# A change to a kernel

A Trainium2 kernel in raw Bass. Each change is traced through the code before it is run; then its result is given, and at the end why.

## The inputs

From the reference program:

~~~python
kernel_name = 'mk_prb_d1_jaxref_r8_79e585'
~~~

The reference program's inputs, by name, type and shape:

~~~text
L0_attn_X: float32 [2, 1024, 128]
L0_attn_Wq: float32 [16, 128, 128]
L0_attn_bq: float32 [16, 128]
L0_attn_Wk: float32 [16, 128, 128]
L0_attn_bk: float32 [16, 128]
L0_attn_Wv: float32 [16, 128, 64]
L0_attn_bv: float32 [16, 64]
L0_attn_Wo: float32 [1024, 128]
L0_attn_bo: float32 [128]
L0_attn_gamma: float32 [128]
L0_attn_beta: float32 [128]
L0_attn_lam: float32 []
L0_ffn_alpha: float32 []
L0_ffn_w_gate: float32 [128, 8]
L0_ffn_b_gate: float32 [8]
L0_ffn_W1m: float32 [128, 512]
L0_ffn_b1m: float32 [512]
L0_ffn_W2m: float32 [512, 128]
L0_ffn_b2m: float32 [128]
L0_ffn_W1e: float32 [8, 128, 512]
L0_ffn_b1e: float32 [8, 512]
L0_ffn_W2e: float32 [8, 512, 128]
L0_ffn_b2e: float32 [8, 128]
~~~

## The kernel

This version passes the check below. Parts that the changes do not touch are left out, as marked.

~~~python
from contextlib import ExitStack
import concourse.bass as bass
from concourse import mybir
F32 = mybir.dt.float32
F32R = mybir.dt.float32r
U32 = mybir.dt.uint32
ALU = mybir.AluOpType
ACT = mybir.ActivationFunctionType
AX = mybir.AxisListType
P = 128
B, S, E = 2, 1024, 128
H, D = 16, 64
TOK = B * S
NT = TOK // P
TB = S // P
IT = B * H
STEPS = IT * TB
QB = 4
KC = S // P
HID, NEXP, TOPK = 512, 8, 2
HC = HID // P
SETS = 1 + B * TOPK
LAG = 3
BANK = 512
UNITS = B * (1 + TOPK) * HC
SET_MAIN = 5 + B
SET_STEPS = SET_MAIN + 1 + 2 * (SETS - 1) + B + 2 * B + (SETS - 1)
COEF_AT, BIAS_AT, SUM_AT, ADD_AT = 20, (21, 22, 25, 26), (28, 29), (33, 36, 41, 44)
W2_AT = (49, 50, 52, 53, 57, 58, 60, 61)
OUT_LAG = 4
SQRT_AT = 5
BODY = 2 * TB
PROJ_AT = (2, 6)
SPLIT_W_AT = 7
W_COLS = 5 * D
LN_EPS = 1e-5
OUT_SCALE = 0.2
QK_SCALE = 0.125
def build(nc, X, Wq, bq, Wk, bk, Wv, bv, Wo, bo, gamma, beta, lam,
          alpha, w_gate, b_gate, W1m, b1m, W2m, b2m, W1e, b1e, W2e, b2e, out):
    v_scratch = nc.dram_tensor("v_scratch", (NT, P, H * D), F32, kind="Internal").ap()
    gate_scratch = nc.dram_tensor("gate_scratch", (1, B * TOPK), F32, kind="Internal").ap()
    with ExitStack() as ctx:
        def sb(name, cols, dt=F32):
            return ctx.enter_context(nc.sbuf_tensor(name, [P, cols], dt))
        def sem(name):
            return ctx.enter_context(nc.semaphore(name))
        x_all = sb("x_all", NT * E)
# ... lines 49 to 60 left out
        v_h = sb("v_h", 2 * KC * D)
        p_mix = sb("p_mix", 4 * S)
        o_t = sb("o_t", 2 * BANK)
        ident = sb("ident", P)
        w1_raw = sb("w1_raw", SETS * HID)
        w2 = sb("w2", SETS * HC * E)
        wqk_raw = sb("wqk_raw", W_COLS)
        wqk_hi = sb("wqk_hi", W_COLS, F32R)
        wqk_lo = sb("wqk_lo", W_COLS, F32R)
        qk_bias = sb("qk_bias", 6 * H)
        bq_in, bk_in, bkx_in = (qk_bias[:, i * H:(i + 1) * H] for i in range(3))
        bias_of = qk_bias[:, 3 * H:6 * H]
        b1_col = sb("b1_col", SETS * HC)
        b2_bc = sb("b2_bc", SETS * E)
        gb_bc = sb("gb_bc", 3 * E)
# ... lines 76 to 99 left out
        zero, eighth = small[:, 242:243], small[:, 243:244]
# ... lines 101 to 113 left out
        ps = ctx.enter_context(nc.psum_tensor("ps", [P, 8 * BANK], F32))
        slot = [ps[:, i * S:(i + 1) * S] for i in range(3)]
# ... lines 116 to 122 left out
        xn_ready, xt_ps, xt_hi, xt_lo = sem("xn_ready"), sem("xt_ps"), sem("xt_hi"), sem("xt_lo")
        wv_split, v_mm, v_evac = sem("wv_split"), sem("v_mm"), sem("v_evac")
        v_stored = [sem(f"v_stored{i}") for i in range(TB)]
        route, route_mm, route_act = sem("route"), sem("route_mm"), sem("route_act")
        gates_out, gates_in, set_step = sem("gates_out"), sem("gates_in"), sem("set_step")
        bias_table, bias_ready = sem("bias_table"), sem("bias_ready")
        w_loaded, w_split, proj_mm = sem("w_loaded"), sem("w_split"), sem("proj_mm")
        hi_done, lo_done, q_crossed = sem("hi_done"), sem("lo_done"), sem("q_crossed")
        v_loaded = [sem(f"v_loaded{i}") for i in range(2)]
        s_ready, max_done, exp_done = sem("s_ready"), sem("max_done"), sem("exp_done")
        recip_done = sem("recip_done")
        scaled, mix_done = sem("scaled"), sem("mix_done")
        pt_ready, pt_evac = sem("pt_ready"), sem("pt_evac")
        pv_done, o_evac, y_mm, y_evac = sem("pv_done"), sem("o_evac"), sem("y_mm"), sem("y_evac")
# ... lines 137 to 139 left out
        stored = sem("stored")
        def after(eng, s, count):
            if not isinstance(count, int) or count > 0:
                eng.wait_ge(s, count)
        def now(g, k, lag=0):
            return not isinstance(g, int) or 0 <= g * BODY + k - lag < STEPS
        def attention(eng, step, lag, beside=None):
            for k in range(BODY):
                step(0, k)
            with eng.Fori(1, STEPS // BODY - 1) as g:
                for k in range(BODY):
                    step(g, k)
            for k in range(BODY):
                step(STEPS // BODY - 1, k)
            for k in range(lag):
                step(STEPS // BODY, k)
                if beside:
                    beside(k)
        TILES = []
        for k in range(BODY):
            TILES += [(k, 0), (k, 1)] + [(k, "proj")] * (k % TB in PROJ_AT)
        SLOT = {tile: n % 3 for n, tile in enumerate(TILES)}
        assert len(TILES) % 3 == 0
        def slot_free(g, tile):
            n = TILES.index(tile) - 3
            g, (k, what) = (g, TILES[n]) if n >= 0 else (g - 1, TILES[n])
            if isinstance(g, int) and (g < 0 or (what == "proj" and not now(g, k, -TB))):
                return None
            if what == "proj":
                return lo_done, 2 * (2 * g + k // TB) + 3 + PROJ_AT.index(k % TB)
            return exp_done, 2 * (g * BODY + k) + what + 1
        def xt_bank(i):
            bank = (6, 7, 2, 3)[i]
            return ps[:, bank * BANK:(bank + 1) * BANK]
        block = ctx.enter_context(nc.Block())
        @block.sync
        def _(sp):
            xv = X.rearrange("b (t p) e -> p (b t) e", p=P)
            half_b = TB // 2
            for part in range(2):
                t = slice(part * half_b, (part + 1) * half_b)
                sp.dma_start(x3[:, t, :], xv[:, t, :]).then_inc(x_loaded[part], 16)
            sp.dma_start(x3[:, TB:NT, :], xv[:, TB:NT, :]).then_inc(x_loaded[2], 16)
            sp.dma_start(wv_raw.rearrange("p (h d) -> p h d", h=H), Wv.rearrange("h e d -> e h d"))\
# ... lines 184 to 190 left out
            def load_set(s_, w1, b1, w2_, b2, loaded):
                sp.dma_start(w1r3[:, s_, :], w1).then_inc(loaded, 16)
                sp.dma_start(w24[:, s_, :, :], w2_.rearrange("(c p) e -> p c e", p=P)).then_inc(loaded, 16)
                sp.dma_start(b1_col[:, s_ * HC:(s_ + 1) * HC], b1).then_inc(loaded, 16)
                sp.dma_start(b2_bc[:, s_ * E:(s_ + 1) * E], b2.partition_broadcast(P)).then_inc(loaded, 16)
            sp.wait_ge(wv_split, 2)
            load_set(0, W1m, b1m, W2m, b2m, main_loaded)
            def cross_q(par):
                cols = slice(par * S, (par + 1) * S)
                for part, crossed in ((q_hi, qx_hi), (q_lo, qx_lo)):
                    for half in range(2):
                        sp.dma_start(crossed[half * D:(half + 1) * D, cols].bitcast(F32),
                                     part[(1 - half) * D:(2 - half) * D, cols].bitcast(F32)).then_inc(q_crossed, 16)
            def load_v(b, h, par):
                sp.dma_start(v_h[:, par * KC * D:(par + 1) * KC * D].rearrange("p (c d) -> p c d", d=D),
                             v_scratch.rearrange("(b c) p (h d) -> b h p c d", b=B, d=D)
                             [bass.ds(b, 1), bass.ds(h, 1), :, :, :].rearrange("o u p c d -> (o u p) c d"))\
                    .then_inc(v_loaded[par], 16)
            def load_w(h):
                for col, src, cols in ((0, Wk, P), (P, Wk, D), (P + D, Wq, P)):
                    sp.dma_start(wqk_raw[:, col:col + cols],
                                 src[bass.ds(h, 1), :, 0:cols].rearrange("o e c -> (o e) c")).then_inc(w_loaded, 16)
            sp.wait_ge(lo_done, 1)
            cross_q(0)
            sp.wait_ge(w_split, 3)
            load_w(1)
            for i in range(NT):
                sp.wait_ge(v_evac, 2 * i + 2)
                sp.dma_start(v_scratch[i, :, :], v_st[:, i % TB, :]).then_inc(v_stored[i % TB], 16)
            sp.wait_ge(w_split, 6)
            load_w(2)
            sp.wait_ge(route, 14)
            sp.dma_start(gate_scratch.rearrange("o (b k) -> (o b) k", b=B), gate_w).then_inc(gates_out, 16)
            for b in range(B):
                for c in range(TOPK):
                    e = sp.value_load(top_idx[b:b + 1, c:c + 1], min_val=0, max_val=NEXP - 1)
                    load_set(1 + TOPK * b + c, W1e[bass.ds(e, 1), :, :].rearrange("o a n -> (o a) n"),
# ... lines 228 to 230 left out
            sp.wait_ge(gates_out, 16)
            sp.dma_start(gates, gate_scratch.rearrange("o n -> (o n)").partition_broadcast(P))\
                .then_inc(gates_in, 16)
            for v in v_stored:
                sp.wait_ge(v, 16 * B)
            load_v(0, 0, 0)
            def prepare(b, n, par):
                h, next_h = n - b * H, (n + 2) % H if isinstance(n, int) else n + 2 - b * H
                sp.wait_ge(lo_done, 2 * n + 1)
                cross_q(par)
                after(sp, pv_done, 2 * n - 2)
                load_v(b, h, par)
                if isinstance(n, int) and n + 2 >= IT:
                    return
                sp.wait_ge(w_split, 3 * n + 6)
                load_w(next_h)
            prepare(0, 1, 1)
            for b in range(B):
                with sp.Fori(b * H // 2 + (b == 0), (b + 1) * H // 2 - 1) as g:
                    for par in range(2):
                        prepare(b, 2 * g + par, par)
                for par in range(2):
                    prepare(b, (b + 1) * H - 2 + par, par)
            ov = out.rearrange("b (t p) e -> p (b t) e", p=P)
            for i in range(NT // 4):
                sp.wait_ge(f_out, i + 1)
                sp.dma_start(ov[:, 4 * i:4 * i + 4, :], y3[:, 4 * i:4 * i + 4, :]).then_inc(stored, 16)
            sp.wait_ge(stored, 16 * NT // 4)
        @block.gpsimd
        def _(pool):
# ... lines 261 to 265 left out
            pool.dma_start(bg_bc, b_gate.partition_broadcast(B)).then_inc(small_loaded, 16)
            pool.dma_start(lam_in, lam.partition_broadcast(P)).then_inc(small_loaded, 16)
            pool.dma_start(al_in, alpha.partition_broadcast(P)).then_inc(small_loaded, 16)
            pool.memset(zero, 0.0).then_inc(id_ready, 1)
            pool.memset(eighth, QK_SCALE).then_inc(id_ready, 1)
            def split_w(n):
                pool.wait_ge(w_loaded, 48 * (n + 1))
                pool.tensor_tensor(wqk_raw[:, 3 * D:], wqk_raw[:, 3 * D:], eighth.to_broadcast([P, P]), ALU.mult)\
                    .then_inc(w_split, 1)
                after(pool, proj_mm, 2 * n)
                pool.wait_ge(w_split, 3 * n + 1)
                pool.tensor_tensor(wqk_hi[:, :], wqk_raw[:, :], zero.to_broadcast([P, W_COLS]), ALU.subtract)\
                    .then_inc(w_split, 1)
                pool.wait_ge(w_split, 3 * n + 2)
                pool.tensor_tensor(wqk_lo[:, :], wqk_raw[:, :], wqk_hi[:, :].bitcast(F32), ALU.subtract)\
                    .then_inc(w_split, 1)
            def start_y():
                pool.wait_ge(rows_loaded, 64)
                pool.tensor_copy(y3, gb_bc[:, 2 * E:3 * E].unsqueeze(1).to_broadcast([P, NT, E]))\
                    .then_inc(y_started, 1)
            bias = b2_bc[:, :].rearrange("p (s e) -> p s e", s=SETS)
            def set_main():
                pool.wait_ge(route, 14)
                pool.tensor_copy(coef[:, 0:1], a_mix).then_inc(set_step, 1)
                pool.tensor_scalar(gb_bc[:, 0:2 * E], gb_bc[:, 0:2 * E], OUT_SCALE, None, ALU.mult)\
                    .then_inc(set_step, 1)
                pool.wait_ge(main_loaded, 64)
                pool.wait_ge(set_step, 1)
                pool.tensor_scalar(bias[:, 0, :], bias[:, 0, :], coef[:, 0:1], None, ALU.mult).then_inc(set_step, 1)
                pool.tensor_scalar(w2[:, 0:HC * E], w2[:, 0:HC * E], coef[:, 0:1], None, ALU.mult)\
                    .then_inc(set_step, 1)
                pool.wait_ge(set_step, 3)
                pool.tensor_tensor(bias[:, 0, :], bias[:, 0, :], gb_bc[:, E:2 * E], ALU.add).then_inc(set_step, 1)
                pool.wait_ge(set_step, 5)
                pool.wait_ge(xn_ready, 2 * B)
                for b in range(B):
                    add_row(bias[:, 0, :], b * TB, (b + 1) * TB)
            def add_row(row, t0, t1):
                xb = x3[:, t0:t1, :]
                pool.tensor_tensor(xb, xb, row.unsqueeze(1).to_broadcast([P, t1 - t0, E]), ALU.add)\
                    .then_inc(set_step, 1)
            def set_expert(n):
                if n == COEF_AT:
                    pool.wait_ge(gates_in, 16)
                    pool.wait_ge(experts_loaded, 64 * (SETS - 1))
                    pool.wait_ge(route, 14)
                    pool.tensor_scalar(coef[:, 1:SETS], gates, a_rest, None, ALU.mult).then_inc(set_step, 1)
                if n in BIAS_AT:
                    s_ = 1 + BIAS_AT.index(n)
                    pool.wait_ge(set_step, SET_MAIN + 1)
                    pool.tensor_scalar(bias[:, s_, :], bias[:, s_, :], coef[:, s_:s_ + 1], None, ALU.mult)\
                        .then_inc(set_step, 1)
                if n in SUM_AT:
                    first = 1 + TOPK * SUM_AT.index(n)
                    pool.wait_ge(set_step, SET_MAIN + SETS)
                    pool.tensor_tensor(bias[:, first, :], bias[:, first, :], bias[:, first + 1, :], ALU.add)\
                        .then_inc(set_step, 1)
                if n in ADD_AT:
                    part = ADD_AT.index(n)
                    pool.wait_ge(set_step, SET_MAIN + SETS + B)
                    add_row(bias[:, 1 + TOPK * (part // 2), :], part * TB // 2, (part + 1) * TB // 2)
                if n in W2_AT:
                    part = W2_AT.index(n)
                    cols = slice((2 + part) * HC * E // 2, (3 + part) * HC * E // 2)
                    s_ = 1 + part // 2
                    pool.tensor_scalar(w2[:, cols], w2[:, cols], coef[:, s_:s_ + 1], None, ALU.mult)\
                        .then_inc(set_step, 1)
            pool.wait_ge(id_ready, 4)
            pool.wait_ge(w_loaded, 48)
            pool.tensor_tensor(wqk_raw[:, 3 * D:], wqk_raw[:, 3 * D:], eighth.to_broadcast([P, P]), ALU.mult)\
                .then_inc(w_split, 1)
            pool.wait_ge(w_split, 2)
            pool.tensor_tensor(wqk_lo[:, :], wqk_raw[:, :], wqk_hi[:, :].bitcast(F32), ALU.subtract)\
                .then_inc(w_split, 1)
            pool.wait_ge(wv_split, 1)
            pool.tensor_tensor(wv_lo, wv_raw, wv_hi.bitcast(F32), ALU.subtract).then_inc(wv_split, 1)
            start_y()
            split_w(1)
            set_main()
            def step(g, k):
                n, km = g * BODY + k, (k - 1) % BODY
                if now(g, k, 1):
                    e1 = p_mix[:, km % 4 * S:(km % 4 + 1) * S]
                    e2 = e2_buf[:, km % 4 * S:(km % 4 + 1) * S]
                    pool.wait_ge(recip_done, 2 * n)
                    pool.tensor_scalar(e2, e2, l_inv[:, 2 * km + 1:2 * km + 2], l1_neg[:, km % 4:km % 4 + 1],
                                       ALU.mult, ALU.mult).then_inc(scaled, 1)
                    pool.wait_ge(scaled, n)
                    pool.tensor_tensor(e1, e1, e2, ALU.add).then_inc(mix_done, 1)
                if k % TB == SPLIT_W_AT and now(g, k, -2 * TB):
                    split_w(g * 2 + k // TB + 2)
                set_expert(n)
                s_ = k - TB - 1
                if isinstance(g, int) and g == STEPS // BODY - 1 and 0 <= s_ < SETS:
                    pool.wait_ge(s_ready, 2 * TB * (IT - 1))
                    pool.tensor_tensor(w1_hi[s_], w1r3[:, s_, :], zero.to_broadcast([P, HID]), ALU.subtract)\
                        .then_inc(w1_split, 1)
                    pool.wait_ge(w1_split, 2 * s_ + 1)
                    pool.tensor_tensor(w1_lo[s_], w1r3[:, s_, :], w1_hi[s_].bitcast(F32), ALU.subtract)\
                        .then_inc(w1_split, 1)
# ... lines 366 to 368 left out
        def _(pe):
            pe.wait_ge(id_ready, 2)
            def turn_x(b):
                for i in range(b * TB, (b + 1) * TB):
                    if i % 4 == 0:
                        pe.wait_ge(xn_ready, i // 4 + 1)
                    mm = pe.transpose(xt_bank(i // 4)[:, i % 4 * P:(i % 4 + 1) * P], p_mix[:, i * E:(i + 1) * E],
                                      ident[:, :])
                    if i % 4 == 3:
                        mm.then_inc(xt_ps, 1)
            def proj(n, w, into):
                t0 = n // H * S
                pe.wait_ge(w_split, 3 * n + 3)
                for j, (wt, a) in enumerate(((wqk_hi, xT_hi), (wqk_lo, xT_hi), (wqk_hi, xT_lo))):
                    for half in range(2):
                        if isinstance(n, int) and n == 0 and j != 1:
                            pe.wait_ge((xt_hi, xt_hi, xt_lo)[j], half + 1)
                        col = half * D if w else 3 * D
                        mm = pe.matmul(into[:, half * BANK:(half + 1) * BANK], wt[:, col:col + P],
                                       a[:, bass.ds(t0 + half * BANK, BANK)], start=j == 0, stop=j == 2)
                mm.then_inc(proj_mm, 1)
            turn_x(0)
            proj(0, 0, slot[0])
            proj(0, 1, slot[2])
            turn_x(1)
            pe.wait_ge(wv_split, 2)
            for i in range(NT):
                for hv in range(2):
                    u = 2 * i + hv
                    bank = 4 + (u + 2) % 4
# ... lines 399 to 408 left out
                    for j, (a, w) in enumerate(((xT_hi, wv_hi), (xT_lo, wv_hi), (xT_hi, wv_lo))):
                        mm = pe.matmul(ps[:, bank * BANK:(bank + 1) * BANK], a[:, i * P:(i + 1) * P],
                                       w[:, hv * BANK:(hv + 1) * BANK], start=j == 0, stop=j == 2)
                    mm.then_inc(v_mm, 1)
            pe.wait_ge(v_evac, 2 * NT)
            def scores(g, k, s):
# ... lines 415 to 419 left out
                for t, (a, ax, b) in enumerate(((q_hi, qx_hi, k_hi), (q_lo, qx_lo, k_hi), (q_hi, qx_hi, k_lo))):
                    for half in range(2):
                        r = (s + half) % 2
                        rows = slice(r * D, (r + 1) * D)
                        mm = pe.matmul(slot[SLOT[tile]][:, half * BANK:(half + 1) * BANK],
                                       (ax if half else a)[rows, q0:q0 + P],
                                       b[rows, k0 + half * BANK:k0 + (half + 1) * BANK], start=t == 0, stop=t == 2)
                mm.then_inc(s_ready, 1)
            def turn(g, k, half):
                n = g * BODY + k - LAG
                if half == 0:
                    pe.wait_ge(mix_done, n + 1)
                after(pe, pt_evac, 2 * n + half)
                pe.nop(nofuse=True)
                rows = slice(half * D, (half + 1) * D)
                for c in range(KC):
                    col = (k - LAG) % 4 * S + c * P
                    mm = pe.transpose(pt_ps[:, c * D:(c + 1) * D], p_mix[rows, col:col + P], ident[rows, rows])
                mm.then_inc(pt_ready, 1)
            def pv(g, kb, c0):
                blk = g * (BODY // QB) + kb
                if c0 == 0:
# ... lines 442 to 450 left out
                if c0 == KC - 2:
                    mm.then_inc(pv_done, 1)
            def out_proj(g, kb):
                head = (g * 2 + kb // 2 - 1) % H
                pe.wait_ge(o_evac, g * (BODY // QB) + kb - 1)
                for t in range(QB):
                    col = (kb % 2) * BANK + t * P
                    mm = pe.matmul(o_ps[:, t * E:(t + 1) * E], o_t[:, col:col + P],
                                   wo_dup[:, bass.ds(head * E, E)], start=True, stop=True, skip_group_check=True)
                mm.then_inc(y_mm, 1)
            def step(g, k):
                kb, j = divmod(k, QB)
                if now(g, k):
                    if k % TB == 0:
                        pe.wait_ge(lo_done, 2 * (g * 2 + k // TB) + 2)
                        pe.wait_ge(q_crossed, 64 * (g * 2 + k // TB + 1))
                    scores(g, k, 0)
                    if j != 2:
                        scores(g, k, 1)
                if now(g, k, LAG):
                    turn(g, k, 0)
                if j == 2 and now(g, k):
                    scores(g, k, 1)
                back = 1 if j == 3 else 2
                if j in (3, 0) and now(g, k - j, back * QB):
                    pv(g, kb - back, 0 if j == 3 else 4)
                    pv(g, kb - back, 2 if j == 3 else 6)
                if j == 1 and now(g, k - j, 2 * QB):
                    out_proj(g, kb)
                if k % TB in PROJ_AT and now(g, k, -TB):
                    free = slot_free(g, (k, "proj"))
                    if free:
                        pe.wait_ge(*free)
                    proj(g * 2 + k // TB + 1, PROJ_AT.index(k % TB), slot[SLOT[k, "proj"]])
                if now(g, k, LAG):
                    turn(g, k, 1)
            def hidden_mm(u):
                b, i = divmod(u, (1 + TOPK) * HC)
                f, c = divmod(i, HC)
                set_ = 0 if f == 0 else TOPK * b + f
                after(pe, h_done, u - 2)
                for j, (w, a) in enumerate(((w1_hi, xT_hi), (w1_lo, xT_hi), (w1_hi, xT_lo))):
                    for half in range(2):
                        t0 = b * S + half * BANK
                        mm = pe.matmul(slot[u % 3][:, half * BANK:(half + 1) * BANK],
                                       w[set_][:, c * P:(c + 1) * P],
                                       a[:, t0:t0 + BANK], start=j == 0, stop=j == 2)
                mm.then_inc(h_mm, 1)
            def output_mm(u):
                b, i = divmod(u, (1 + TOPK) * HC)
# ... lines 501 to 504 left out
                for t in range(TB):
                    out_ps = ps[:, 6 * BANK + t * E:6 * BANK + (t + 1) * E]
                    mm = pe.matmul(out_ps, hidden[u % 4][:, t * P:(t + 1) * P],
                                   w24[:, 0 if f == 0 else TOPK * b + f, c, :],
                                   start=i == 0 and t % 4 == 0, stop=i == (1 + TOPK) * HC - 1,
                                   skip_group_check=True)
                mm.then_inc(out_mm, 1)
            def start_hidden(k):
                if k == 1:
                    pe.wait_ge(exp_done, 2 * STEPS)
                    pe.wait_ge(w1_split, 2 * SETS)
                if 1 <= k <= OUT_LAG:
                    hidden_mm(k - 1)
# ... lines 518 to 527 left out
                    pe.wait_ge(set_step, SET_STEPS)
                if u >= OUT_LAG:
                    output_mm(u - OUT_LAG)
        @block.scalar
        def _(act):
            for col, src, cols in ((P + D, Wq, P), (0, Wk, P), (P, Wk, D)):
                act.dma_start(wqk_raw[:, col:col + cols], src[0, :, 0:cols]).then_inc(w_loaded, 16)
            act.dma_start(bq_in, bq).then_inc(bias_loaded, 16)
            act.dma_start(bk_in, bk).then_inc(bias_loaded, 16)
            for half in range(2):
                act.dma_start(bkx_in[half * D:(half + 1) * D, :], bk[(1 - half) * D:(2 - half) * D, :])\
                    .then_inc(bias_loaded, 16)
            def high_x(i):
                act.wait_ge(xt_ps, i + 1)
                act.activation(xT_hi[:, i * BANK:(i + 1) * BANK], xt_bank(i), ACT.Copy,
                               accum_out=rowsum[:, i:i + 1]).then_inc(xt_hi, 1)
            def sqrt_var(b):
                act.wait_ge(ln_step, 7 * b + 3)
                act.activation(std_x[:, b * TB:(b + 1) * TB], var_x[:, b * TB:(b + 1) * TB], ACT.Sqrt)\
                    .then_inc(sqrt_done, 1)
            sqrt_var(0)
            act.wait_ge(w_split, 1)
            act.activation(wqk_hi[:, :], wqk_raw[:, :], ACT.Copy).then_inc(w_split, 1)
            high_x(0)
            high_x(1)
            act.wait_ge(wv_loaded, 16)
            act.activation(wv_hi, wv_raw, ACT.Copy).then_inc(wv_split, 1)
            sqrt_var(1)
            act.wait_ge(bias_loaded, 64)
            bias3 = bias_of.rearrange("p (h w) -> p h w", w=3)
            act.mul(bias3[:, :, 0], bq_in, QK_SCALE).then_inc(bias_table, 1)
            act.activation(bias3[:, :, 1], bk_in, ACT.Copy).then_inc(bias_table, 1)
            act.activation(bias3[:, :, 2], bkx_in, ACT.Copy).then_inc(bias_table, 1)
            act.wait_ge(bias_table, 3)
            def next_bias(n, par):
                act.activation(bias_now[par], bias_of[:, bass.ds(n % H * 3, 3)], ACT.Copy).then_inc(bias_ready, 1)
            def high_part(n, par, w, tile):
                act.wait_ge(bias_ready, n + 1)
                act.wait_ge(proj_mm, 2 * n + 1 + w)
                if w == 0:
                    act.activation(q_hi[:, par * S:(par + 1) * S], tile, ACT.Identity, bias=bias_now[par][:, 0:1],
                                   scale=1.0).then_inc(hi_done, 1)
                else:
                    for half in range(2):
                        hi = act.activation(k_hi[:, par * S + half * BANK:par * S + (half + 1) * BANK],
                                            tile[:, half * BANK:(half + 1) * BANK], ACT.Identity,
                                            bias=bias_now[par][:, 1 + half:2 + half], scale=1.0)
                    hi.then_inc(hi_done, 1)
            next_bias(0, 0)
            high_part(0, 0, 0, slot[0])
# ... lines 578 to 582 left out
            def exps(g, k, s):
                n = g * BODY + k
                act.wait_ge(max_done, 2 * n + s + 1)
                if s == 0:
                    after(act, pt_ready, 2 * (n - 3))
                else:
                    after(act, mix_done, n - 3)
                m, l = (k % 2) * 2 + s, (k % 4) * 2 + s
                act.activation((p_mix, e2_buf)[s][:, k % 4 * S:(k % 4 + 1) * S], slot[SLOT[k, s]], ACT.Exp,
                               bias=neg_max[:, m:m + 1], scale=1.0, accum_out=l_sum[:, l:l + 1])\
                    .then_inc(exp_done, 1)
            def evac_pt(g, k, half):
                kb, j = divmod(k - LAG, QB)
                if half == 0 and isinstance(g, int) and g * BODY + k == LAG:
                    for v in v_stored:
                        act.wait_ge(v, 16 * B)
                if half == 0 and j == 0:
                    after(act, pv_done, g * (BODY // QB) + kb - 1)
                act.wait_ge(pt_ready, 2 * (g * BODY + k - LAG) + half + 1)
                act.activation(pt4[:, kb % 2, :, j * P + half * D:j * P + (half + 1) * D],
                               pt_ps.rearrange("p (c q) -> p c q", c=KC), ACT.Copy).then_inc(pt_evac, 1)
            def step(g, k):
                p = k - 1
                if p % TB in PROJ_AT and now(g, p, -TB):
                    high_part(g * 2 + p // TB + 1, (p // TB + 1) % 2, PROJ_AT.index(p % TB),
                              slot[SLOT[p, "proj"]])
                if now(g, k, LAG):
                    evac_pt(g, k, 0)
                if now(g, k):
                    exps(g, k, 0)
                if k % TB in PROJ_AT and now(g, k):
                    exps(g, k, 1)
                if now(g, k, LAG):
                    evac_pt(g, k, 1)
                if k % TB not in PROJ_AT and now(g, k):
                    exps(g, k, 1)
                n, par = g * 2 + k // TB + 1, (k // TB + 1) % 2
                if k % TB == 0 and now(g, k, -TB):
                    next_bias(n, par)
            def gelu(u):
                if u == SQRT_AT:
                    act.wait_ge(lny, 10)
                    act.activation(std_x, var_x, ACT.Sqrt).then_inc(lny_sqrt, 1)
                b, i = divmod(u, (1 + TOPK) * HC)
                f, c = divmod(i, HC)
                col = (0 if f == 0 else TOPK * b + f) * HC + c
                act.wait_ge(h_mm, u + 1)
                after(act, out_mm, u - 3)
                act.activation(hidden[u % 4], slot[u % 3], ACT.Gelu_apprx_tanh, bias=b1_col[:, col:col + 1],
                               scale=1.0).then_inc(h_done, 1)
            def start_gelu(k):
                if k == 2:
                    act.wait_ge(set_step, SET_STEPS)
                if 2 <= k <= 4:
                    gelu(k - 2)
# ... lines 638 to 641 left out
        def _(dve):
# ... lines 643 to 645 left out
            def inv_std(t, s, base):
                dve.reciprocal(rstd_x[:, t], std_x[:, t]).then_inc(s, 1)
                dve.wait_ge(s, base + 1)
                dve.tensor_tensor(tmp_x[:, t], rstd_x[:, t], rstd_x[:, t], ALU.mult).then_inc(s, 1)
                dve.wait_ge(s, base + 2)
                dve.scalar_tensor_tensor(out=tmp_x[:, t], in0=tmp_x[:, t], scalar=-0.5, in1=var_x[:, t],
                                         op0=ALU.mult, op1=ALU.mult).then_inc(s, 1)
                dve.wait_ge(s, base + 3)
                dve.scalar_tensor_tensor(out=rstd_x[:, t], in0=tmp_x[:, t], scalar=1.5, in1=rstd_x[:, t],
                                         op0=ALU.add, op1=ALU.mult).then_inc(s, 1)
            def low_x(i):
                dve.wait_ge(xt_hi, i + 1)
                dve.tensor_tensor(xT_lo[:, i * BANK:(i + 1) * BANK], xt_bank(i),
                                  xT_hi[:, i * BANK:(i + 1) * BANK].bitcast(F32), ALU.subtract).then_inc(xt_lo, 1)
            def stats(t0, t1):
                for t in range(t0, t1):
                    last = dve.bn_stats(parts[:, t, :], x3[:, t, :])
                return last
            def moments_of(b):
                dve.wait_ge(ln_step, 7 * b + 1)
                for t in range(b * TB, (b + 1) * TB):
                    last = dve.bn_aggr(moments[:, t, :], parts[:, t, :])
                last.then_inc(ln_step, 1)
                dve.wait_ge(ln_step, 7 * b + 2)
                dve.tensor_scalar(var_x[:, b * TB:(b + 1) * TB], moments[:, b * TB:(b + 1) * TB, 1],
                                  LN_EPS, None, ALU.add).then_inc(ln_step, 1)
            def normalise(b):
                dve.wait_ge(sqrt_done, b + 1)
                inv_std(slice(b * TB, (b + 1) * TB), ln_step, 7 * b + 3)
                dve.wait_ge(ln_step, 7 * b + 7)
                for t in range(b * TB, (b + 1) * TB):
                    norm = dve.tensor_scalar(xn3[:, t, :], x3[:, t, :], moments[:, t, 0:1], rstd_x[:, t:t + 1],
                                             ALU.subtract, ALU.mult)
                    if t % 4 == 3:
                        norm.then_inc(xn_ready, 1)
# ... lines 681 to 692 left out
            normalise(1)
            def low_part(n, par, w, tile):
                dve.wait_ge(hi_done, 2 * n + 1 + w)
                if w == 0:
# ... lines 697 to 700 left out
                else:
                    for half in range(2):
                        cols = slice(par * S + half * BANK, par * S + (half + 1) * BANK)
                        lo = dve.scalar_tensor_tensor(out=k_lo[:, cols], in0=tile[:, half * BANK:(half + 1) * BANK],
                                                      scalar=bias_now[par][:, 1 + half:2 + half],
                                                      in1=k_hi[:, cols].bitcast(F32), op0=ALU.add, op1=ALU.subtract)
                    lo.then_inc(lo_done, 1)
            def evac_v(first, end):
                for u in range(first, end):
                    i, hv = divmod(u, 2)
                    bank = 4 + (u + 2) % 4
                    dve.wait_ge(v_mm, u + 1)
                    if hv == 0:
                        after(dve, v_stored[i % TB], 16 * (i // TB))
                    dve.tensor_tensor(v_st[:, i % TB, hv * BANK:(hv + 1) * BANK],
                                      ps[:, bank * BANK:(bank + 1) * BANK],
                                      bv_bc[:, hv * BANK:(hv + 1) * BANK], ALU.add).then_inc(v_evac, 1)
# ... lines 718 to 722 left out
            dve.wait_ge(route, 1)
            dve.tensor_scalar(mean_tok, mean_tok, 1.0 / S, None, ALU.mult).then_inc(route, 1)
            dve.wait_ge(rows_loaded, 64)
            evac_v(0, 12)
# ... lines 727 to 734 left out
            dve.wait_ge(route, 6)
            dve.tensor_scalar(prob, prob, lg_sum, None, ALU.mult).then_inc(route, 1)
            dve.wait_ge(route, 7)
            dve.max(top8, prob).then_inc(route, 1)
# ... lines 739 to 743 left out
            dve.wait_ge(route, 11)
            dve.tensor_scalar(gate_w, top8[:, 0:TOPK], lg_sum, None, ALU.mult).then_inc(route, 1)
            dve.tensor_scalar(lam_neg, lam_in, -1.0, None, ALU.mult).then_inc(route, 1)
            dve.tensor_scalar(a_rest, a_mix, -1.0, 1.0, ALU.mult, ALU.add).then_inc(route, 1)
            evac_v(20, 2 * NT)
            def row_max(g, k, s):
                m = (k % 2) * 2 + s
                dve.wait_ge(s_ready, 2 * (g * BODY + k) + s + 1)
                dve.tensor_reduce(neg_max[:, m:m + 1], slot[SLOT[k, s]], AX.X, ALU.max, negate=True)\
                    .then_inc(max_done, 1)
            def add_y(g, kb):
                if isinstance(g, int) and g == 0 and kb == 2:
                    dve.wait_ge(y_started, 1)
                dve.wait_ge(y_mm, g * (BODY // QB) + kb - 1)
                tile0 = (g * 2 + kb // 2 - 1) // H * TB + (kb % 2) * QB
                for t in range(QB):
                    tile = y_acc[:, bass.ds((tile0 + t) * E, E)]
                    r1 = (((kb - 2) * QB + t) % BODY) * 2
                    add = dve.scalar_tensor_tensor(out=tile, in0=o_ps[:, t * E:(t + 1) * E],
                                                   scalar=l_inv[:, r1:r1 + 1], in1=tile,
                                                   op0=ALU.mult, op1=ALU.add)
                add.then_inc(y_evac, 1)
            def step(g, k):
                kb, j = divmod(k, QB)
                m, km = g * BODY + k - 1, (k - 1) % BODY
                l, r, e = (km % 4) * 2, km * 2, km % 4
                def inv_sums():
                    dve.wait_ge(exp_done, 2 * m + 2)
                    after(dve, scaled, m - 3)
                    dve.reciprocal(l_inv[:, r:r + 2], l_sum[:, l:l + 2]).then_inc(recip_done, 1)
                    dve.tensor_scalar(l1_neg[:, e:e + 1], l_sum[:, l:l + 1], lam_neg, None, ALU.mult)\
                        .then_inc(recip_done, 1)
                if j == 3 and now(g, k, 1):
                    inv_sums()
                if now(g, k):
                    row_max(g, k, 0)
                if j == 2 and now(g, k, 1):
                    inv_sums()
                p = k - 1
                if p % TB in PROJ_AT and now(g, p, -TB):
                    low_part(g * 2 + p // TB + 1, (p // TB + 1) % 2, PROJ_AT.index(p % TB),
                             slot[SLOT[p, "proj"]])
                if now(g, k):
                    row_max(g, k, 1)
                if j < 2 and now(g, k, 1):
                    inv_sums()
                if j == 0 and now(g, k - j, 2 * QB):
                    dve.wait_ge(pv_done, g * (BODY // QB) + kb - 1)
                    dve.tensor_copy(o_t[:, (kb % 2) * BANK:(kb % 2 + 1) * BANK], o_ps).then_inc(o_evac, 1)
                if j == 1 and now(g, k - j, 2 * QB):
                    add_y(g, kb)
            def norm_y(part):
                half = part % 2
                tiles = slice(half * TB, (half + 1) * TB)
                yb = y3[:, tiles, :]
                def over_tokens(v):
                    return v[:, tiles].unsqueeze(2).to_broadcast([P, TB, E])
                if part in (0, 1):
                    dve.wait_ge(y_evac, STEPS // QB)
                    dve.tensor_reduce(sum_x[:, tiles], yb, AX.X, ALU.add).then_inc(lny, 1)
                    if half:
                        dve.wait_ge(lny, 2)
                        dve.tensor_scalar(mean_x, sum_x, 1.0 / E, None, ALU.mult).then_inc(lny, 1)
                elif part in (2, 3):
                    dve.wait_ge(lny, 3)
# ... lines 809 to 818 left out
            def finish_y(part):
                if part == 0:
                    dve.wait_ge(lny_sqrt, 1)
                    inv_std(slice(0, NT), lny, 10)
                elif part <= 3 * B:
                    b, what = divmod(part - 1, 3)
                    tiles = slice(b * TB, (b + 1) * TB)
                    yb = y3[:, tiles, :]
                    other = (rstd_x[:, tiles].unsqueeze(2).to_broadcast([P, TB, E]),
                             gb_bc[:, 0:E].unsqueeze(1).to_broadcast([P, TB, E]), x3[:, tiles, :])[what]
                    dve.wait_ge(lny, 13 + part)
                    dve.tensor_tensor(yb, yb, other, (ALU.mult, ALU.mult, ALU.add)[what]).then_inc(lny, 1)
            def sum_up(b):
                dve.wait_ge(lny, 17 + 3 * b)
                dve.wait_ge(out_mm, (b + 1) * UNITS // B)
                for quad in range(2):
                    bank = ps[:, (6 + quad) * BANK:(7 + quad) * BANK]
                    part = y_acc[:, (2 * b + quad) * BANK:(2 * b + quad + 1) * BANK]
                    dve.tensor_tensor(part, part, bank, ALU.add).then_inc(f_out, 1)
# ... lines 838 to 844 left out
_INS = ["L0_attn_X", "L0_attn_Wq", "L0_attn_bq", "L0_attn_Wk", "L0_attn_bk", "L0_attn_Wv", "L0_attn_bv",
# ... lines 846 to 848 left out
def kernel(**inputs):
# ... lines 850 to 854 left out
    for name in _INS:
# ... lines 856 to 862 left out
        args.append(nc.dram_tensor(f"in_{name}", a.shape, mybir.dt.from_np(a.dtype), kind="ExternalInput").ap())
    args.append(nc.dram_tensor("out", (B, S, E), F32, kind="ExternalOutput").ap())
# ... lines 865 to 868 left out
~~~

## The check

Each version is built for the chip and then run in the instruction-level simulator with its race detector on. The run must end, and the outputs must be finite and agree with the reference within bounds. A version can fail by a data race, a semaphore race, a deadlock, NaN or inf, wrong values, a read of memory that it has not written, or a refusal by the build. The simulator fills memory that was never written with NaN and refuses most reads of bytes that still belong to an earlier tile.

## Change 1, to the kernel above

~~~diff
--- before.py
+++ after.py
@@ -33,12 +33,14 @@
 PROJ_AT = (2, 6)
 SPLIT_W_AT = 7
 W_COLS = 5 * D
+NW = 2
 LN_EPS = 1e-5
 OUT_SCALE = 0.2
 QK_SCALE = 0.125
 def build(nc, X, Wq, bq, Wk, bk, Wv, bv, Wo, bo, gamma, beta, lam,
           alpha, w_gate, b_gate, W1m, b1m, W2m, b2m, W1e, b1e, W2e, b2e, out):
     v_scratch = nc.dram_tensor("v_scratch", (NT, P, H * D), F32, kind="Internal").ap()
+    w_scratch = nc.dram_tensor("w_scratch", (2 * H, P, W_COLS), F32, kind="Internal").ap()
     gate_scratch = nc.dram_tensor("gate_scratch", (1, B * TOPK), F32, kind="Internal").ap()
     with ExitStack() as ctx:
         def sb(name, cols, dt=F32):
@@ -64,9 +66,9 @@
         ident = sb("ident", P)
         w1_raw = sb("w1_raw", SETS * HID)
         w2 = sb("w2", SETS * HC * E)
-        wqk_raw = sb("wqk_raw", W_COLS)
-        wqk_hi = sb("wqk_hi", W_COLS, F32R)
-        wqk_lo = sb("wqk_lo", W_COLS, F32R)
+        wqk_raw = sb("wqk_raw", 2 * W_COLS)
+        wqk_hi = sb("wqk_hi", NW * W_COLS, F32R)
+        wqk_lo = sb("wqk_lo", NW * W_COLS, F32R)
         qk_bias = sb("qk_bias", 6 * H)
         bq_in, bk_in, bkx_in = (qk_bias[:, i * H:(i + 1) * H] for i in range(3))
         bias_of = qk_bias[:, 3 * H:6 * H]
@@ -126,7 +128,8 @@
         route, route_mm, route_act = sem("route"), sem("route_mm"), sem("route_act")
         gates_out, gates_in, set_step = sem("gates_out"), sem("gates_in"), sem("set_step")
         bias_table, bias_ready = sem("bias_table"), sem("bias_ready")
-        w_loaded, w_split, proj_mm = sem("w_loaded"), sem("w_split"), sem("proj_mm")
+        w_loaded, w_ready = [[sem(f"{what}{i}") for i in range(NW)] for what in ("w_loaded", "w_ready")]
+        w_split, w_stored, proj_mm = sem("w_split"), sem("w_stored"), sem("proj_mm")
         hi_done, lo_done, q_crossed = sem("hi_done"), sem("lo_done"), sem("q_crossed")
         v_loaded = [sem(f"v_loaded{i}") for i in range(2)]
         s_ready, max_done, exp_done = sem("s_ready"), sem("max_done"), sem("exp_done")
@@ -171,6 +174,10 @@
         def xt_bank(i):
             bank = (6, 7, 2, 3)[i]
             return ps[:, bank * BANK:(bank + 1) * BANK]
+        def raw_w(n, c0, c1):
+            return wqk_raw[:, n % 2 * W_COLS + c0:n % 2 * W_COLS + c1]
+        def w_of(part, n):
+            return part[:, n % NW * W_COLS:(n % NW + 1) * W_COLS]
         block = ctx.enter_context(nc.Block())
         @block.sync
         def _(sp):
@@ -206,19 +213,26 @@
                              v_scratch.rearrange("(b c) p (h d) -> b h p c d", b=B, d=D)
                              [bass.ds(b, 1), bass.ds(h, 1), :, :, :].rearrange("o u p c d -> (o u p) c d"))\
                     .then_inc(v_loaded[par], 16)
-            def load_w(h):
+            def load_w(n):
+                after(sp, w_ready[n % NW], 32 * (n // NW))
                 for col, src, cols in ((0, Wk, P), (P, Wk, D), (P + D, Wq, P)):
-                    sp.dma_start(wqk_raw[:, col:col + cols],
-                                 src[bass.ds(h, 1), :, 0:cols].rearrange("o e c -> (o e) c")).then_inc(w_loaded, 16)
+                    sp.dma_start(raw_w(n, col, col + cols), src[n, :, 0:cols]).then_inc(w_loaded[n % NW], 16)
+            def store_w(n):
+                sp.wait_ge(w_ready[n % NW], 32 * (n // NW + 1))
+                for i, part in enumerate((wqk_hi, wqk_lo)):
+                    sp.dma_start(w_scratch[2 * n + i, :, :], w_of(part, n).bitcast(F32)).then_inc(w_stored, 16)
+            def reload_w(n):
+                for i, part in enumerate((wqk_hi, wqk_lo)):
+                    sp.dma_start(w_of(part, n).bitcast(F32), w_scratch[2 * (n - H) + i, :, :]).then_inc(w_ready[n % NW], 16)
             sp.wait_ge(lo_done, 1)
             cross_q(0)
-            sp.wait_ge(w_split, 3)
             load_w(1)
             for i in range(NT):
                 sp.wait_ge(v_evac, 2 * i + 2)
                 sp.dma_start(v_scratch[i, :, :], v_st[:, i % TB, :]).then_inc(v_stored[i % TB], 16)
-            sp.wait_ge(w_split, 6)
-            load_w(2)
+                if i % 2 and i // 2 < NW:
+                    store_w(i // 2)
+                    load_w(i // 2 + 2)
             sp.wait_ge(route, 14)
             sp.dma_start(gate_scratch.rearrange("o (b k) -> (o b) k", b=B), gate_w).then_inc(gates_out, 16)
             for b in range(B):
@@ -234,23 +248,22 @@
             for v in v_stored:
                 sp.wait_ge(v, 16 * B)
             load_v(0, 0, 0)
-            def prepare(b, n, par):
-                h, next_h = n - b * H, (n + 2) % H if isinstance(n, int) else n + 2 - b * H
+            def prepare(n):
+                par = n % 2
                 sp.wait_ge(lo_done, 2 * n + 1)
                 cross_q(par)
                 after(sp, pv_done, 2 * n - 2)
-                load_v(b, h, par)
-                if isinstance(n, int) and n + 2 >= IT:
-                    return
-                sp.wait_ge(w_split, 3 * n + 6)
-                load_w(next_h)
-            prepare(0, 1, 1)
-            for b in range(B):
-                with sp.Fori(b * H // 2 + (b == 0), (b + 1) * H // 2 - 1) as g:
-                    for par in range(2):
-                        prepare(b, 2 * g + par, par)
-                for par in range(2):
-                    prepare(b, (b + 1) * H - 2 + par, par)
+                load_v(n // H, n % H, par)
+                if NW <= n + NW - 1 < H:
+                    store_w(n + NW - 1)
+                if n + NW + 1 < H:
+                    load_w(n + NW + 1)
+                if H <= n + 2 < IT:
+                    sp.wait_ge(w_stored, 32 * H)
+                    sp.wait_ge(proj_mm, 2 * n + 2)
+                    reload_w(n + 2)
+            for n in range(1, IT):
+                prepare(n)
             ov = out.rearrange("b (t p) e -> p (b t) e", p=P)
             for i in range(NT // 4):
                 sp.wait_ge(f_out, i + 1)
@@ -269,16 +282,16 @@
             pool.memset(zero, 0.0).then_inc(id_ready, 1)
             pool.memset(eighth, QK_SCALE).then_inc(id_ready, 1)
             def split_w(n):
-                pool.wait_ge(w_loaded, 48 * (n + 1))
-                pool.tensor_tensor(wqk_raw[:, 3 * D:], wqk_raw[:, 3 * D:], eighth.to_broadcast([P, P]), ALU.mult)\
+                hi, lo = w_of(wqk_hi, n), w_of(wqk_lo, n)
+                pool.wait_ge(w_loaded[n % NW], 48 * (n // NW + 1))
+                pool.tensor_tensor(raw_w(n, 3 * D, W_COLS), raw_w(n, 3 * D, W_COLS), eighth.to_broadcast([P, P]), ALU.mult)\
                     .then_inc(w_split, 1)
-                after(pool, proj_mm, 2 * n)
-                pool.wait_ge(w_split, 3 * n + 1)
-                pool.tensor_tensor(wqk_hi[:, :], wqk_raw[:, :], zero.to_broadcast([P, W_COLS]), ALU.subtract)\
+                after(pool, proj_mm, 2 * (n - NW) + 2)
+                pool.wait_ge(w_split, 2 * n + 1)
+                pool.tensor_tensor(hi, raw_w(n, 0, W_COLS), zero.to_broadcast([P, W_COLS]), ALU.subtract)\
                     .then_inc(w_split, 1)
-                pool.wait_ge(w_split, 3 * n + 2)
-                pool.tensor_tensor(wqk_lo[:, :], wqk_raw[:, :], wqk_hi[:, :].bitcast(F32), ALU.subtract)\
-                    .then_inc(w_split, 1)
+                pool.wait_ge(w_split, 2 * n + 2)
+                pool.tensor_tensor(lo, raw_w(n, 0, W_COLS), hi.bitcast(F32), ALU.subtract).then_inc(w_ready[n % NW], 32)
             def start_y():
                 pool.wait_ge(rows_loaded, 64)
                 pool.tensor_copy(y3, gb_bc[:, 2 * E:3 * E].unsqueeze(1).to_broadcast([P, NT, E]))\
@@ -331,16 +344,17 @@
                     pool.tensor_scalar(w2[:, cols], w2[:, cols], coef[:, s_:s_ + 1], None, ALU.mult)\
                         .then_inc(set_step, 1)
             pool.wait_ge(id_ready, 4)
-            pool.wait_ge(w_loaded, 48)
-            pool.tensor_tensor(wqk_raw[:, 3 * D:], wqk_raw[:, 3 * D:], eighth.to_broadcast([P, P]), ALU.mult)\
+            pool.wait_ge(w_loaded[0], 48)
+            pool.tensor_tensor(raw_w(0, 3 * D, W_COLS), raw_w(0, 3 * D, W_COLS), eighth.to_broadcast([P, P]), ALU.mult)\
                 .then_inc(w_split, 1)
             pool.wait_ge(w_split, 2)
-            pool.tensor_tensor(wqk_lo[:, :], wqk_raw[:, :], wqk_hi[:, :].bitcast(F32), ALU.subtract)\
-                .then_inc(w_split, 1)
+            pool.tensor_tensor(w_of(wqk_lo, 0), raw_w(0, 0, W_COLS), w_of(wqk_hi, 0).bitcast(F32), ALU.subtract)\
+                .then_inc(w_ready[0], 32)
             pool.wait_ge(wv_split, 1)
             pool.tensor_tensor(wv_lo, wv_raw, wv_hi.bitcast(F32), ALU.subtract).then_inc(wv_split, 1)
             start_y()
-            split_w(1)
+            for n in range(1, NW):
+                split_w(n)
             set_main()
             def step(g, k):
                 n, km = g * BODY + k, (k - 1) % BODY
@@ -352,8 +366,8 @@
                                        ALU.mult, ALU.mult).then_inc(scaled, 1)
                     pool.wait_ge(scaled, n)
                     pool.tensor_tensor(e1, e1, e2, ALU.add).then_inc(mix_done, 1)
-                if k % TB == SPLIT_W_AT and now(g, k, -2 * TB):
-                    split_w(g * 2 + k // TB + 2)
+                if k % TB == SPLIT_W_AT and g * 2 + k // TB + NW < H:
+                    split_w(g * 2 + k // TB + NW)
                 set_expert(n)
                 s_ = k - TB - 1
                 if isinstance(g, int) and g == STEPS // BODY - 1 and 0 <= s_ < SETS:
@@ -376,20 +390,20 @@
                                       ident[:, :])
                     if i % 4 == 3:
                         mm.then_inc(xt_ps, 1)
-            def proj(n, w, into):
+            def proj(n, par, w_count, w, into):
                 t0 = n // H * S
-                pe.wait_ge(w_split, 3 * n + 3)
+                pe.wait_ge(w_ready[par], w_count)
                 for j, (wt, a) in enumerate(((wqk_hi, xT_hi), (wqk_lo, xT_hi), (wqk_hi, xT_lo))):
                     for half in range(2):
                         if isinstance(n, int) and n == 0 and j != 1:
                             pe.wait_ge((xt_hi, xt_hi, xt_lo)[j], half + 1)
-                        col = half * D if w else 3 * D
+                        col = par * W_COLS + (half * D if w else 3 * D)
                         mm = pe.matmul(into[:, half * BANK:(half + 1) * BANK], wt[:, col:col + P],
                                        a[:, bass.ds(t0 + half * BANK, BANK)], start=j == 0, stop=j == 2)
                 mm.then_inc(proj_mm, 1)
             turn_x(0)
-            proj(0, 0, slot[0])
-            proj(0, 1, slot[2])
+            proj(0, 0, 32, 0, slot[0])
+            proj(0, 0, 32, 1, slot[2])
             turn_x(1)
             pe.wait_ge(wv_split, 2)
             for i in range(NT):
@@ -481,7 +495,7 @@
                     free = slot_free(g, (k, "proj"))
                     if free:
                         pe.wait_ge(*free)
-                    proj(g * 2 + k // TB + 1, PROJ_AT.index(k % TB), slot[SLOT[k, "proj"]])
+                    proj(g * 2 + k // TB + 1, (k // TB + 1) % 2, 32 * (g + k // TB + 1), PROJ_AT.index(k % TB), slot[SLOT[k, "proj"]])
                 if now(g, k, LAG):
                     turn(g, k, 1)
             def hidden_mm(u):
@@ -531,7 +545,7 @@
         @block.scalar
         def _(act):
             for col, src, cols in ((P + D, Wq, P), (0, Wk, P), (P, Wk, D)):
-                act.dma_start(wqk_raw[:, col:col + cols], src[0, :, 0:cols]).then_inc(w_loaded, 16)
+                act.dma_start(raw_w(0, col, col + cols), src[0, :, 0:cols]).then_inc(w_loaded[0], 16)
             act.dma_start(bq_in, bq).then_inc(bias_loaded, 16)
             act.dma_start(bk_in, bk).then_inc(bias_loaded, 16)
             for half in range(2):
@@ -547,7 +561,7 @@
                     .then_inc(sqrt_done, 1)
             sqrt_var(0)
             act.wait_ge(w_split, 1)
-            act.activation(wqk_hi[:, :], wqk_raw[:, :], ACT.Copy).then_inc(w_split, 1)
+            act.activation(w_of(wqk_hi, 0), raw_w(0, 0, W_COLS), ACT.Copy).then_inc(w_split, 1)
             high_x(0)
             high_x(1)
             act.wait_ge(wv_loaded, 16)
~~~

### Trace

1. The diff, in order.
 - `NW = 2`; new DRAM `w_scratch` (32, 128, 320).
 - `wqk_raw`, `wqk_hi`, `wqk_lo` grow from 320 to 640 columns, two slots each.
 - `w_loaded` becomes two semaphores; `w_ready` (two) and `w_stored` are new; `w_split` stays.
 - `raw_w` and `w_of` select slot n % 2.
 - SP: `load_w(n)` waits on `w_ready`; `store_w` copies hi and lo to DRAM; `reload_w` brings them back for n >= 16; `prepare` is unrolled for n = 1..31.
 - Pool: `split_w(n)` writes slot n % 2, waits `proj_mm` 2(n-2)+2, ends with `w_ready` += 32; it runs for n < 16 only.
 - PE: `proj` takes a slot and a `w_ready` count.
 - ACT: initial loads and the first hi copy use slot 0.

2. Space and rules. Growth is 3 x 320 x 4 = 3840 bytes per partition. The total cannot be formed, since many allocations are left out. Four semaphores net are added, against the 256 on the core, of which some are reserved. `w_scratch[...]` and `w_of(...).bitcast(F32)` are both [128, 320] fp32, so no cast occurs and an SP DMA is legal. Matmul operands remain F32R columns of the same buffers.

3. Counts on `w_split`. Head 0: Pool multiply gives 1, ACT copy gives 2. Head n: multiply gives 2n+1, hi gives 2n+2. Lo waits 2n+2, so the `w_ready` increment that follows also covers hi. For n = 1 this is 3 and 4; for n = 15 it is 31 and 32. These agree.

4. Counts on `w_ready`. Even and odd slots each receive 32 per head. PE waits `32 * (g + k // TB + 1)`: g = 0, k = 2 is head 1, slot 1, count 32; g = 0, k = 10 is head 2, slot 0, count 64; g = 7, k = 10 is head 16, slot 0, count 288 = 32 x 9. Head 31 comes at g = 15, k = 2, slot 1, count 512. All equal 32(n//2+1). Heads 16 and later are filled by two DMAs of 16. `reload_w(n+2)` waits for `proj_mm` 2n+2, which follows PE's wait for head n's fill, so two reloads of one slot do not share an unfinished count.

5. Does mixing a compute increment of 32 and DMA increments on one semaphore break something? The Trainium skill's overview lists compute increments of 1 and DMA increments of 16, and its DMA page advises a dedicated semaphore that is 0 at first DMA use. `w_ready[0]` stands at 256 when head 16 is reloaded. The arithmetic is exact and every wait is for the full count, but whether the builder minds cannot be settled from the lines; it remains a lesser risk.

6. Is Pool's `g * 2 + k // TB + NW < H` evaluated on a register? The call is left out. `set_expert(n)` compares n with 20 and up to 61, so those trips need Python integers; what the hidden call does with later trips stays unseen. With integers, head n-2, k = 7 issues `split_w(n)`, n = 2..15, after `split_w(1)` in the prologue.

7. Deadlock. At i = 3 SP holds in `store_w(1)` for `split_w(1)`. That needs `load_w(1)`, already issued, plus `wv_split` 1 and `rows_loaded` 64, none of which depends on later V stores. Middle trip: `split_w(8)` at head 6 needs `load_w(8)`, issued in `prepare(5)` after `lo_done` 11 and `pv_done` 8, and `store_w(6)`'s wait for split 6, done at head 4. No cycle. `prepare(14)` stores 15, waits `w_stored` 512 = 16 heads x 32, and waits `proj_mm` 30; all are reachable. Last reload is head 31 in `prepare(29)`.

8. Raw slots. `load_w(2)` overwrites raw slot 0 after `w_ready[0]` >= 32. That is the lo subtraction of head 0, which itself waited for ACT's hi copy. `load_w(3)` waits `w_ready[1]` >= 32. Each later load waits for the split two heads back. Closed. `w_loaded[n % 2]` gets 48 per head, and the next load on that semaphore follows the split that consumed the last, so counts do not mix.

9. DRAM scratch. Stores run 0 and 1 in the V loop, then 2..15 in `prepare(1)`..`prepare(14)`. Every reload follows `sp.wait_ge(w_stored, 32 * H)`, the full total, so each byte read back was written.

10. What stops a slot being overwritten while a store still reads it? `store_w(0)` reads hi and lo slot 0 by DMA and increments `w_stored`. `split_w(2)` then writes the same slot 0. Its waits are `w_loaded[0]` >= 96, `proj_mm` >= 2, and `w_split` 5 and 6. None is reached by the store's increment. `w_stored` is waited for only on SP, from head 14 on, and Pool never waits on it. In the middle, `store_w(6)` and `split_w(8)` stand the same way; at the end, `store_w(13)` and `split_w(15)`.

11. Does the issue order close this? SP issues `store_w(0)` before `load_w(2)`, and Pool waits for that load. SP only issues the store there. The Trainium skill's DMA page says completion is not FIFO per issuing engine, and that the ordering an author has is the completion semaphore. It also says that within one queue of one SDMA engine a later descriptor's completion implies that an earlier one has finished reading. Both transfers have 128 partitions, which gives k = 16, so on silicon the read would probably be over. That is an implicit property of descriptor placement, not a semaphore edge. `v_stored`, with one semaphore per slot, shows a style in which the passing code does not lean on queue order. A detector that uses completion semaphores finds the DMA read and Pool's write unordered.

12. Step 10 does not extend to reloads: before `reload_w(16)`, `w_stored` 512 and `proj_mm` 30 cover the store and the matmuls reading slot 0. For later heads no store remains and `proj_mm` covers the readers.

13. Weighing. Counts, progress and values hold. The fault is the unordered pair: the `store_w(n)` read of `wqk_hi`/`wqk_lo` against the `split_w(n + 2)` write, first at n = 0. Values would probably survive in time, since the split comes much later, so the likely failure is a reported data race. The remaining doubts are a detector that credits same-queue read order, and the mixed increments of step 5. The forecast is a data race.

Verdict before the run: it fails with a data race (chance of passing: 37 in 100).

### Result

The version passed the check.

## Why change 1 passed

A near version was refused by the build:

~~~text
AssertionError: a register-held lhsT / LDWEIGHTS address is not supported with float32r operands
  line 533, in _: attention(pe, step, QB + 3, start_hidden)
  line 154, in attention: step(g, k)
  line 498, in step: proj(g * 2 + k // TB + 1, PROJ_AT.index(k % TB), slot[SLOT[k, "proj"]])
  line 401, in proj: mm = pe.matmul(into[:, half * BANK:(half + 1) * BANK], wt[:, bass.ds(w0 + col, P)],
~~~

From that version to this one (the hunks that bear on the fault; 4 others are left out):

~~~diff
--- before.py
+++ after.py
@@ -34,5 +34,5 @@
 SPLIT_W_AT = 7
 W_COLS = 5 * D
-NW = 7
+NW = 2
 LN_EPS = 1e-5
 OUT_SCALE = 0.2
@@ -215,14 +215,14 @@
                     .then_inc(v_loaded[par], 16)
             def load_w(n):
-                sp.wait_ge(w_ready, 32 * (n - 1))
+                after(sp, w_ready[n % NW], 32 * (n // NW))
                 for col, src, cols in ((0, Wk, P), (P, Wk, D), (P + D, Wq, P)):
-                    sp.dma_start(raw_w(n, col, col + cols), src[n, :, 0:cols]).then_inc(w_loaded, 16)
+                    sp.dma_start(raw_w(n, col, col + cols), src[n, :, 0:cols]).then_inc(w_loaded[n % NW], 16)
             def store_w(n):
-                sp.wait_ge(w_ready, 32 * (n + 1))
+                sp.wait_ge(w_ready[n % NW], 32 * (n // NW + 1))
                 for i, part in enumerate((wqk_hi, wqk_lo)):
                     sp.dma_start(w_scratch[2 * n + i, :, :], w_of(part, n).bitcast(F32)).then_inc(w_stored, 16)
             def reload_w(n):
                 for i, part in enumerate((wqk_hi, wqk_lo)):
-                    sp.dma_start(w_of(part, n).bitcast(F32), w_scratch[2 * (n - H) + i, :, :]).then_inc(w_ready, 16)
+                    sp.dma_start(w_of(part, n).bitcast(F32), w_scratch[2 * (n - H) + i, :, :]).then_inc(w_ready[n % NW], 16)
             sp.wait_ge(lo_done, 1)
             cross_q(0)
@@ -261,4 +261,5 @@
                 if H <= n + 2 < IT:
                     sp.wait_ge(w_stored, 32 * H)
+                    sp.wait_ge(proj_mm, 2 * n + 2)
                     reload_w(n + 2)
             for n in range(1, IT):
@@ -283,5 +284,5 @@
             def split_w(n):
                 hi, lo = w_of(wqk_hi, n), w_of(wqk_lo, n)
-                pool.wait_ge(w_loaded, 48 * (n + 1))
+                pool.wait_ge(w_loaded[n % NW], 48 * (n // NW + 1))
                 pool.tensor_tensor(raw_w(n, 3 * D, W_COLS), raw_w(n, 3 * D, W_COLS), eighth.to_broadcast([P, P]), ALU.mult)\
                     .then_inc(w_split, 1)
@@ -390,19 +391,18 @@
                     if i % 4 == 3:
                         mm.then_inc(xt_ps, 1)
-            def proj(n, w, into):
+            def proj(n, par, w_count, w, into):
                 t0 = n // H * S
-                pe.wait_ge(w_ready, 32 * n + 32)
-                w0 = n % NW * W_COLS
+                pe.wait_ge(w_ready[par], w_count)
                 for j, (wt, a) in enumerate(((wqk_hi, xT_hi), (wqk_lo, xT_hi), (wqk_hi, xT_lo))):
                     for half in range(2):
                         if isinstance(n, int) and n == 0 and j != 1:
                             pe.wait_ge((xt_hi, xt_hi, xt_lo)[j], half + 1)
-                        col = half * D if w else 3 * D
-                        mm = pe.matmul(into[:, half * BANK:(half + 1) * BANK], wt[:, bass.ds(w0 + col, P)],
+                        col = par * W_COLS + (half * D if w else 3 * D)
+                        mm = pe.matmul(into[:, half * BANK:(half + 1) * BANK], wt[:, col:col + P],
                                        a[:, bass.ds(t0 + half * BANK, BANK)], start=j == 0, stop=j == 2)
                 mm.then_inc(proj_mm, 1)
             turn_x(0)
-            proj(0, 0, slot[0])
-            proj(0, 1, slot[2])
+            proj(0, 0, 32, 0, slot[0])
+            proj(0, 0, 32, 1, slot[2])
             turn_x(1)
             pe.wait_ge(wv_split, 2)
@@ -496,5 +496,5 @@
                     if free:
                         pe.wait_ge(*free)
-                    proj(g * 2 + k // TB + 1, PROJ_AT.index(k % TB), slot[SLOT[k, "proj"]])
+                    proj(g * 2 + k // TB + 1, (k // TB + 1) % 2, 32 * (g + k // TB + 1), PROJ_AT.index(k % TB), slot[SLOT[k, "proj"]])
                 if now(g, k, LAG):
                     turn(g, k, 1)
~~~

`store_w(n)` reads a `wqk_hi`/`wqk_lo` slot by DMA, and `split_w(n + 2)` rewrites it. For n up to 13, the last head whose slot Pool rewrites, every call order puts `load_w(n + 2)` directly after `store_w(n)` on SP, and Pool begins with `pool.wait_ge(w_loaded[n % NW], 48 * (n // NW + 1))`. By the DMA page, a later descriptor's completion on one queue of one SDMA engine means an earlier one has finished reading. Both transfers span 128 partitions, so k = 16 by that page, and the full 48 covers every engine. That the race detector accepts this for the same reason is likely; the run does not print it. Reloads, which have no Pool wait, are held by `sp.wait_ge(w_stored, 32 * H)` for the stores and by `sp.wait_ge(proj_mm, 2 * n + 2)` for the matmuls.

The near version shows another place that could break. With `NW = 7`, `w0 = n % NW * W_COLS` depends on the register `g` inside `Fori`, and `wt[:, bass.ds(w0 + col, P)]` gave lhsT a register-held address, which the message refuses for float32r. That rule comes from the message. `BODY = 2 * TB` is two heads per trip, so with `NW = 2` the slot `(k // TB + 1) % 2` is a Python integer. `col = par * W_COLS + (half * D if w else 3 * D)` then gives the static slice `wt[:, col:col + P]`; the count in `pe.wait_ge(w_ready[par], w_count)` and the moving operand's offset `t0` stay register-held, which the message does not refuse.

The trace in hindsight. Step 11 went wrong. It stated the read-completion guarantee and k = 16, then set them aside: "A detector that uses completion semaphores finds the DMA read and Pool's write unordered." That was assumed about the detector. The printed order `store_w(i // 2)`, `load_w(i // 2 + 2)`, the same order in `prepare`, and Pool's wait on the full `w_loaded` count show the edge. Step 10's "None is reached by the store's increment" is true but looked only for the store's own semaphore; step 13 inherited the error.

Step 2 noted only that the operands stay F32R; no step asked whether the stationary address is static, the point on which the near version fell. `col = par * W_COLS + ...` and the call's `(k // TB + 1) % 2` answer it.

Step 5's worry did not stop this run. The DMA page's "must be 0 at first DMA use" still stands against `w_ready[0]` at 256, and the chip side is not run. The other counts recheck.

To carry over. When a slot is copied out by DMA and then refilled, check whether the writer waits on a later full-count DMA from the same queue over the same engines, which covers the earlier DMA's reads. When float32r weights become multi-slot inside a `Fori`, check that the lhsT column is a Python integer.
